# A change to a kernel

A Trainium2 kernel in raw Bass. Each change is traced through the code before it is run; then its result is given, and at the end why.

## The inputs

From the reference program:

~~~python
kernel_name = 'mk_sandwich_d1_jaxref_r2_320b6b'
_drawn_inputs = setup_inputs
def setup_inputs(seed: int=0):
    np.random.seed(seed)
    _w = jnp.asarray
    def _L0_attn_setup():
        import jax, jax.numpy as jnp
        import numpy as np
        D_MODEL = 512
        NUM_HEADS = 16
        HEAD_DIM = D_MODEL // NUM_HEADS
        ALPHA = 1.0
        key = jax.random.key(seed)
        ks = jax.random.split(key, 9)
        B, T, D = (2, 1024, D_MODEL)
        s = 1.0 / np.sqrt(D)
        inp = {'x': jax.random.normal(ks[0], (B, T, D), dtype=jnp.float32), 'Wq': jax.random.uniform(ks[1], (D, D), jnp.float32, -s, s), 'bq': jax.random.uniform(ks[2], (D,), jnp.float32, -s, s), 'Wk': jax.random.uniform(ks[3], (D, D), jnp.float32, -s, s), 'bk': jax.random.uniform(ks[4], (D,), jnp.float32, -s, s), 'Wv': jax.random.uniform(ks[5], (D, D), jnp.float32, -s, s), 'bv': jax.random.uniform(ks[6], (D,), jnp.float32, -s, s), 'Wo': jax.random.uniform(ks[7], (D, D), jnp.float32, -s, s), 'bo': jax.random.uniform(ks[8], (D,), jnp.float32, -s, s)}
        return inp
    _L0_attn_in = _L0_attn_setup()
    def _L0_ffn_setup():
        import jax, jax.numpy as jnp
        import numpy as np
        IN_FEATURES = 512
        ACT_BITS = 4
        def _hadamard(size: int) -> np.ndarray:
            h = np.array([[1.0]], dtype=np.float64)
            while h.shape[0] < size:
                h = np.block([[h, h], [h, -h]])
            return (h / np.sqrt(size)).astype(np.float32)
        def _quantize_activations(x, bits=ACT_BITS):
            pos = 2 ** (bits - 1) - 1
            neg = 2 ** (bits - 1)
            scale = jnp.clip(jnp.max(jnp.abs(jax.lax.stop_gradient(x)), axis=-1, keepdims=True), 1e-05) / pos
            q = jnp.clip(jnp.round(x / scale), -neg, pos) * scale
            return x + jax.lax.stop_gradient(q - x)
        def _ternary_quantize_ste(w):
            scale = jnp.clip(jnp.mean(jnp.abs(jax.lax.stop_gradient(w)), axis=1, keepdims=True), 1e-05)
            n = w / scale
            tern = jnp.where(n > 0.5, 1.0, jnp.where(n < -0.5, -1.0, 0.0))
            q = tern * scale
            return w + jax.lax.stop_gradient(q - w)
        key = jax.random.key(seed)
        k1, k2 = jax.random.split(key)
        x = jax.random.normal(k1, (8, 4096, IN_FEATURES), dtype=jnp.float32)
        bound = 1.0 / np.sqrt(IN_FEATURES)
        weight = jax.random.uniform(k2, (512, IN_FEATURES), dtype=jnp.float32, minval=-bound, maxval=bound)
        return {'x': x, 'weight': weight}
    _L0_ffn_in = _L0_ffn_setup()
    _d = {'L0_attn_x': _L0_attn_in['x'], 'L0_attn_Wq': _L0_attn_in['Wq'], 'L0_attn_bq': _L0_attn_in['bq'], 'L0_attn_Wk': _L0_attn_in['Wk'], 'L0_attn_bk': _L0_attn_in['bk'], 'L0_attn_Wv': _L0_attn_in['Wv'], 'L0_attn_bv': _L0_attn_in['bv'], 'L0_attn_Wo': _L0_attn_in['Wo'], 'L0_attn_bo': _L0_attn_in['bo'], 'L0_ffn_weight': _L0_ffn_in['weight']}
    _x0 = _d['L0_attn_x']
    _d['L0_attn_x'] = jax.random.normal(jax.random.fold_in(jax.random.key(seed), 1), (8, 1024, 512), dtype=_x0.dtype)
    del _x0
    return _d
def setup_inputs(seed=0):
    import zlib
    import numpy as np
    out = dict(_drawn_inputs(seed))
    spreads = {}
    factors = {}
    for name, (base, spread) in spreads.items():
        noise = np.random.default_rng([zlib.crc32(name.encode()), seed]).standard_normal(out[name].shape)
        drawn = base * np.exp(spread * noise) if base else spread * noise
        out[name] = jnp.asarray(drawn.astype(out[name].dtype))
    for name, factor in factors.items():
        out[name] = (out[name] * factor).astype(out[name].dtype)
    return out
~~~

## The kernel

This version passes the check below. Parts that the changes do not touch are left out, as marked.

~~~python
from contextlib import ExitStack
import concourse.bass as bass
from concourse import mybir
P = 128
B, T, D = 8, 1024, 512
NH, HD = 16, 32
TT = T // P
KC = D // P
HALF = T // 2
EPS = 1e-5
QMAX = 7.0
ROUND = 1.5 * 2.0 ** 23
SCALE = float(HD) ** -0.5
HAD = float(D) ** -0.5
LOW = -3.0e38
PRIME = 1
SX, SW = 2.0 ** 4, 2.0 ** 6
SQ = SX * SW
SS = SQ * SQ
# ... lines 20 to 24 left out
SPAN, DEPTH = 16.9, 8.0
MEAN, VARIANCE = 1.0, (2.0 ** -2, 2.0 ** 12)
TP = 2
W2 = TP * P
STEPS = B * T // W2
# ... lines 30 to 47 left out
AX_X = mybir.AxisListType.X
AX_XY = mybir.AxisListType.XY
def until(eng, sem, value):
    if value > 0:
        eng.wait_ge(sem, value)
def fast_path(nc, x, wqT, wkT, wvT, woT, bq, bk, bv, bo, wff, had16, identity, window, ident16,
              rows_const, headsel, bias_cols, out, flag_sb):
    with ExitStack() as ctx:
        def sb(name, shape, dt):
            return ctx.enter_context(nc.sbuf_tensor("f_" + name, shape, dt))
        def sem(name):
            return ctx.enter_context(nc.semaphore("f_" + name))
        def ps(name):
            return ctx.enter_context(nc.psum_tensor("f_" + name, [P, D], F32))
# ... lines 62 to 66 left out
        def bank(kind, i=0):
            return ps_job[place_of(kind, i)]
# ... lines 69 to 78 left out
        V = [sb(f"V{i}", [P, TP, D], F32) for i in range(2)]
        Vmix = [sb(f"Vmix{i}", [P, TP, D], F32) for i in range(3)]
        PT = [sb(f"PT{i}", [P, 4, W2], F32) for i in range(2)]
# ... lines 82 to 91 left out
        bias = sb("bias", [P, 4, KC], F32)
        xin = [sb(f"xin{i}", [P, TP, D], F32) for i in range(2)]
        y = sb("y", [P, TP, D], F32)
        x1 = [sb(f"x1{i}", [P, TP, D], F32) for i in range(2)]
        z = sb("z", [P, TP, D], F32)
        folded_x = sb("folded_x", [P, TP, D], F32)
# ... lines 98 to 104 stand in the diff
        rmax = sb("rmax", [P, 2, 2 * NH], F32)
        mh = sb("mh", [P, P], F16)
        mrow = sb("mrow", [4 * NH, P], F16)
        small = sb("small", [P, 64], F32)
        nmax = sb("nmax", [P, STEPS], F32)
        mmin = sb("mmin", [P, STEPS], F32)
        guard = sb("guard", [P, 16], F32)
# ... lines 112 to 122 stand in the diff
        ffcol = small[:, 46:62].rearrange("p (a c) -> p a c", c=KC)
        minus_half = sb("minus_half", [P, TP], F32)
# ... lines 125 to 131 stand in the diff
        vo_in = [sem(f"vo_in{i}") for i in range(2)]
# ... lines 133 to 136 left out
        pool_consts = sem("pool_consts")
# ... lines 138 to 151 left out
        xn_made = sem("xn_made")
# ... lines 153 to 158 stand in the diff
        first_log = sem("first_log")
        first_guess = sem("first_guess")
        first_step = sem("first_step")
        front_step = sem("front_step")
# ... lines 163 to 192 left out
        xres_in = [sem(f"xres_in{i}") for i in range(2)]
# ... lines 194 to 203 stand in the diff
        x2h_made = sem("x2h_made")
        x2l_made = sem("x2l_made")
        h_product = sem("h_product")
        qinv_made = sem("qinv_made")
        rounded = sem("rounded")
        q_made = sem("q_made")
        q_turned = sem("q_turned")
# ... lines 211 to 218 stand in the diff
        out_done = sem("out_done")
        guard_step = sem("guard_step")
# ... lines 221 to 225 left out
        fftern = x1[0][:].bitcast(BF16).rearrange("p a n -> p (a n)").rearrange("p (c n) -> p c n", n=D)
# ... lines 227 to 231 left out
        def tern_bank(c):
            return bank("tern", c // 2)[:, c % 2 * W2:(c % 2 + 1) * W2].bitcast(BF16)
        def has(s):
            return 0 <= s < STEPS
# ... lines 236 to 245 left out
        def stack_piece(n, part, r):
            which = ((0, 2), (0, 3), (1, 2))[part]
# ... lines 248 to 251 left out
        def _(sp):
# ... lines 253 to 358 left out
            last = STEPS - 1
# ... lines 360 to 367 left out
        def _(pool):
            nc.gpsimd.memset(ones[:], 1.0 / SQ).then_inc(pool_consts, 1)
            nc.gpsimd.memset(minus_half[:], -0.5).then_inc(pool_consts, 1)
            nc.gpsimd.memset(round_col[:], ROUND).then_inc(pool_consts, 1)
# ... lines 372 to 388 stand in the diff
                for odd in range(2):
# ... lines 390 to 393 left out
            def heads_low(s, g):
                pool.wait_ge(OTh_made, 4 * s + g + 1)
                nc.gpsimd.tensor_tensor(OT[s % 2][1][:, g, :], o32[:, g % 2, :], OT[s % 2][0][:, g, :],
                                        ALU.subtract).then_inc(OTl_made, 1)
            def square_of(n, pair):
                pool.wait_ge(qk_high, 8 * n + 4 * pair + 4)
                until(pool, norms_product, n)
# ... lines 401 to 403 left out
            def finish_out(k):
                for t in range(TP):
                    pool.wait_ge(z_normed, TP * k + t + 1)
                    nc.gpsimd.tensor_tensor(z[:, t, :], z[:, t, :], x1[k % 2][:, t, :],
# ... lines 408 to 414 stand in the diff
            pool.wait_ge(qk_low, 8)
            for r in range(4):
                pool.dma_start(*stack_piece(0, 2, r)).then_inc(first_stacked, 16)
            for s in range(STEPS - 1):
                n, m, k = s + 1, s + 2, s - 1
                square_of(n, 0)
# ... lines 421 to 438 stand in the diff
                    heads_low(s, 1)
# ... lines 440 to 443 left out
            last = STEPS - 1
# ... lines 445 to 472 stand in the diff
                nc.scalar.activation(W[n][0][:, chunks], wstage[i][:, chunks], ACT.Copy,
# ... lines 474 to 478 left out
            def first_root():
                act.wait_ge(f_veps_made, 1)
                nc.scalar.activation(f_rstd, f_veps, ACT.Ln).then_inc(first_log, 1)
                act.wait_ge(first_log, 1)
                nc.scalar.activation(f_rstd, f_rstd, ACT.Exp, scale=-0.5).then_inc(first_guess, 1)
            def sum_ff():
                act.wait_ge(ff_in, 16)
                for c in range(KC):
                    nc.scalar.activation(fftmp[:, c, :], ffstage[:, c, :], ACT.Abs,
                                         accum_out=ffcol[:, 0, c:c + 1]).then_inc(ff_abs, 1)
# ... lines 489 to 495 left out
            def front_norm(m, t):
                act.wait_ge(f_off_made, m + 1)
                nc.scalar.activation(xin[m % 2][:, t, :], xin[m % 2][:, t, :], ACT.Identity, bias=f_off[:, t:t + 1],
                                     scale=f_rstd[:, t:t + 1]).then_inc(xn_made, 1)
# ... lines 500 to 503 left out
            def qk_high_part(n, g):
# ... lines 505 to 512 left out
                for m in range(2):
                    nc.scalar.activation(stage[:, 2 * m, g, :], bank("qk", g)[:, m * W2:(m + 1) * W2], ACT.Identity,
                                         bias=bias[:, m, g:g + 1]).then_inc(qk_high, 1)
# ... lines 516 to 525 left out
            def exps(s, g, half):
                act.wait_ge(keyed, 2 * (4 * s + g) + half + 1)
                until(act, pv_done, 4 * s + g - 1)
                dst, src = PT[g % 2][:, 2 * half:2 * half + 2, :], ps_st[half][:].rearrange("p (r n) -> p r n", r=2)
                if s % PER:
                    nc.scalar.activation(dst, src, ACT.Exp, scale=1.0 / SS).then_inc(expd, 1)
                else:
                    nc.scalar.activation(dst[0:SUB, :, 0:SUB], src[0:SUB, :, 0:SUB], ACT.Exp, scale=1.0 / SS)
                    nc.scalar.activation(dst[:, :, SUB:W2], src[:, :, SUB:W2], ACT.Exp,
                                         scale=1.0 / SS).then_inc(expd, 1)
            def invert(s, g):
                act.wait_ge(pv_done, 4 * s + g + 1)
                until(act, o32_made, 4 * s + g - 1)
# ... lines 539 to 542 left out
            def heads_high(s, g):
                act.wait_ge(o32_made, 4 * s + g + 1)
                nc.scalar.activation(OT[s % 2][0][:, g, :], o32[:, g % 2, :],
# ... lines 546 to 560 stand in the diff
                nc.scalar.activation(qT[:, t], bank("q", t)[:, 0:D // 2].bitcast(BF16).rearrange("p (c n) -> p c n", c=KC),
                                     ACT.Copy).then_inc(qT_made, 1)
            def norm_z(k):
                act.wait_ge(z_cols, k + 1)
                for t in range(TP):
                    nc.scalar.activation(z[:, t, :], z[:, t, :], ACT.Identity, bias=z_off[:, t:t + 1],
                                         scale=z_mul[:, t:t + 1]).then_inc(z_normed, 1)
            first_root()
            front_norm(0, 0)
# ... lines 570 to 575 left out
            front_norm(1, 0)
            front_norm(1, 1)
# ... lines 578 to 588 left out
            for s in range(STEPS - 1):
# ... lines 590 to 594 left out
                keep_max(s)
# ... lines 596 to 601 stand in the diff
                    round_levels(k - 1, 0)
                if has(m):
                    front_norm(m, 1)
# ... lines 605 to 610 stand in the diff
                    keep_ffscale()
                    keep_tern()
                if has(m):
                    front_high(m)
                exps(s, 1, 0)
                exps(s, 1, 1)
                if has(k - 1):
                    round_levels(k - 1, 1)
                    level(k - 1, 1)
                    keep_q(k - 1, 0)
                invert(s, 0)
# ... lines 622 to 639 left out
            last = STEPS - 1
            keep_max(last)
# ... lines 642 to 647 stand in the diff
            round_levels(last - 2, 1)
            keep_q(last - 2, 0)
            exps(last, 1, 0)
            exps(last, 1, 1)
# ... lines 652 to 664 left out
            norm_z(last - 2)
# ... lines 666 to 671 stand in the diff
            level(last - 1, 1)
            keep_q(last - 1, 0)
            keep_q(last - 1, 1)
# ... lines 675 to 680 stand in the diff
            level(last, 1)
            keep_q(last, 0)
            keep_q(last, 1)
            norm_z(last)
        @block.vector
        def _(dve):
            fsteps, bsteps = [0], [0]
            def qk_weights_low(i, half):
                dve.wait_ge(w_high, 2 * i + half + 1)
                n, chunks = "qk"[i], slice(2 * half, 2 * half + 2)
                nc.vector.scalar_tensor_tensor(W[n][1][:, chunks], wstage[i][:, chunks], WSCALE[n], W[n][0][:, chunks],
                                               ALU.mult, ALU.subtract).then_inc(w_low, 1)
            def vo_weights_low(i):
                dve.wait_ge(w_high, 5 + i)
                n = "vo"[i]
                nc.vector.scalar_tensor_tensor(W[n][1][:], wstage[2 + i], WSCALE[n], W[n][0][:],
                                               ALU.mult, ALU.subtract).then_inc(w_low, 1)
            def scale_bias():
                dve.wait_ge(bias_in, 16)
                nc.vector.tensor_reduce(guard[:, 4:5], bias[:, 0:3], AX_XY, ALU.max,
                                        apply_absolute_value=True).then_inc(bias_step, 1)
                nc.vector.tensor_reduce(guard[:, 5:6], bias[:, 3], AX_X, ALU.max,
                                        apply_absolute_value=True).then_inc(bias_step, 1)
# ... lines 704 to 710 left out
            def weight_guard(i):
# ... lines 712 to 714 left out
                nc.vector.tensor_reduce(guard[:, i:i + 1], W[n][0][:], AX_XY, ALU.max,
                                        apply_absolute_value=True).then_inc(bias_step, 1)
# ... lines 717 to 730 left out
            def ternary():
# ... lines 732 to 740 left out
                for c in range(KC):
                    step(nc.vector.tensor_scalar(fftmp[:, c, :], ffstage[:, c, :], ffcol[:, 3, c:c + 1], None,
                                                 ALU.is_lt))
                    step(nc.vector.scalar_tensor_tensor(fftern[:, c, :], ffstage[:, c, :], ffcol[:, 2, c:c + 1],
                                                        fftmp[:, c, :], ALU.is_gt, ALU.subtract))
# ... lines 746 to 749 left out
            def fold_bias():
                dve.wait_ge(bo_in, 16)
                dve.wait_ge(bv_product, 1)
                nc.vector.tensor_tensor(bo_bc[:], bank("bv")[:], bo_bc[:], ALU.add).then_inc(bo_folded, 1)
            def fnote(ins):
                fsteps[0] += 1
                ins.then_inc(front_step, 1)
            def note(ins):
                bsteps[0] += 1
                ins.then_inc(back_step, 1)
            def settled():
                dve.wait_ge(back_step, bsteps[0])
            def front_stats(m):
# ... lines 763 to 777 stand in the diff
                until(dve, x_turned, 32 * m)
                nc.vector.scalar_tensor_tensor(xl[:], xin[m % 2][:], SX, xh[:], ALU.mult,
                                               ALU.subtract).then_inc(xl_made, 1)
            def qk_low_part(n, g):
                dve.wait_ge(qk_high, 8 * n + 2 * g + 2)
                if g == 0:
                    until(dve, stacked, stacked_by(n))
                    if n == 1:
                        dve.wait_ge(first_stacked, 16 * 4)
                for m in range(2):
                    nc.vector.scalar_tensor_tensor(stage[:, 2 * m + 1, g, :], bank("qk", g)[:, m * W2:(m + 1) * W2],
                                                   bias[:, m, g:g + 1], stage[:, 2 * m, g, :], ALU.add,
                                                   ALU.subtract).then_inc(qk_low, 1)
            def keep_norms(n):
                dve.wait_ge(norms_product, n + 1)
                nc.vector.tensor_reduce(nmax[:, n:n + 1], bank("norms")[:], AX_X, ALU.max).then_inc(norms_kept, 1)
            def maxima(n, i):
# ... lines 795 to 797 left out
                nc.vector.tensor_reduce(rmax[:, n % 2, SLOTS * i:SLOTS * i + SLOTS],
                                        score_bank(n, i)[:, 0:SLOTS * BW].rearrange("q (i k) -> q i k", k=BW),
                                        AX_X, ALU.max).then_inc(max_found, 1)
            def split_max(n):
                dve.wait_ge(max_found, 4 * n + 4)
                nc.vector.tensor_reduce(mmin[:, n:n + 1], rmax[:, n % 2, :], AX_X, ALU.min).then_inc(min_found, 1)
                until(dve, max_turned, n)
# ... lines 805 to 807 left out
                nc.vector.scalar_tensor_tensor(mh[:, 2 * NH:4 * NH], rmax[:, n % 2, :], -1.0 / SQ,
                                               mh[:, 0:2 * NH], ALU.mult, ALU.subtract)\
                  .then_inc(max_parts, 1)
            def normalise(s, g):
                dve.wait_ge(inverse_made, 4 * s + g + 1)
                until(dve, OTl_made, 4 * s + g - 1)
# ... lines 814 to 817 left out
                                        ALU.mult).then_inc(o_error, 1)
# ... lines 819 to 830 stand in the diff
                if k == 0 and t == 0:
                    dve.wait_ge(bo_folded, 1)
                nc.vector.scalar_tensor_tensor(y[:, t, :], bank("y", t)[:], -1.0 / (SQ * SW), bo_bc[:],
# ... lines 834 to 848 stand in the diff
                nc.vector.tensor_tensor(y[:, t, 0:W2], left, right, ALU.add).then_inc(halved, 1)
                nc.vector.tensor_tensor(y[:, t, W2:D], left, right, ALU.subtract).then_inc(halved, 1)
            def fold_again(k, t):
                dve.wait_ge(halved, 2 * (TP * k + t) + 2)
                until(dve, x2l_made, TP * (k - 1) + t + 1)
                quarters = y[:, t, :].rearrange("p (h q n) -> p h q n", h=2, q=2)
                turned = folded_x[:, t, :].rearrange("p (h q n) -> p h q n", h=2, q=2)
# ... lines 856 to 868 stand in the diff
                nc.vector.scalar_tensor_tensor(x2l[:, t, :], folded_x[:, t, :], SX, x2h[:, t, :], ALU.mult,
                                               ALU.subtract).then_inc(x2l_made, 1)
# ... lines 871 to 884 stand in the diff
                if k == 0 and t == 0:
                    dve.wait_ge(ffscale_kept, 1)
                if t == 0:
# ... lines 888 to 908 stand in the diff
            qk_weights_low(0, 1)
            qk_weights_low(1, 0)
            qk_weights_low(1, 1)
# ... lines 912 to 918 stand in the diff
            qk_low_part(0, 2)
# ... lines 920 to 928 left out
            for s in range(STEPS - 1):
# ... lines 930 to 936 left out
                if has(m):
# ... lines 938 to 945 stand in the diff
                qk_low_part(n, 3)
# ... lines 947 to 972 left out
                normalise(s, 1)
# ... lines 974 to 989 stand in the diff
            find_scale(last - 2, 1)
# ... lines 991 to 1000 left out
            fold(last - 1, 1)
# ... lines 1002 to 1012 stand in the diff
            y_out(last, 1)
# ... lines 1014 to 1020 left out
            scale_out(last - 1, 0)
# ... lines 1022 to 1035 stand in the diff
                ins.then_inc(guard_step, 1)
                dve.wait_ge(guard_step, gs[0])
            dve.wait_ge(norms_kept, STEPS)
            for i in range(2):
                rows = slice(i * 64, (i + 1) * 64)
                judged(nc.vector.tensor_reduce(guard[rows, 6 + i:7 + i], nmax[rows, :], AX_X, ALU.max))
# ... lines 1042 to 1069 stand in the diff
                    if kc % 2 == 0:
# ... lines 1071 to 1075 left out
            def spread_ffscale():
                claim("ffscale", 0, 0)
                pe.wait_ge(ff_step, FF_STEPS)
                for c in range(KC):
                    mm = pe.matmul(bank("ffscale")[:, c * P:(c + 1) * P], whole_ones, z[:, 0, c * P:(c + 1) * P],
# ... lines 1081 to 1345 left out
def general_path(nc, x, wqT, wkT, wvT, woT, bq, bk, bv, bo, wff, hadamard, identity, decay, maskT, rank3, out):
    with ExitStack() as ctx:
        def sb(name, shape, dt):
            return ctx.enter_context(nc.sbuf_tensor("g_" + name, shape, dt))
        def sem(name):
            return ctx.enter_context(nc.semaphore("g_" + name))
        bank = ctx.enter_context(nc.psum_tensor("g_bank", [P, 2 * T], F32))
        headout = ctx.enter_context(nc.psum_tensor("g_headout", [P, T], F32))
        sums = ctx.enter_context(nc.psum_tensor("g_sums", [P, T], F32))
# ... lines 1355 to 1371 left out
        X = sb("X", [P, TT, D], F32)
# ... lines 1373 to 1376 left out
        V = sb("V", [P, TT, D], F32)
        OT = sb("OT", [P, KC, T], F32)
        PT = sb("PT", [P, 2, T], F32)
        recip = sb("recip", [P, T], F32)
        norm = sb("norm", [P, 2, D], F32)
        q16 = V[:, 0:TT // 2, :].bitcast(BF16).rearrange("p a n -> p (a n)").rearrange("p (t n) -> p t n", n=D)
        qT = OT[:, 0:KC // 2, :].bitcast(BF16).rearrange("p a n -> p (a n)").rearrange("p (c n) -> p c n", n=T)
        bnst = sb("bnst", [P, TT, 6], F32)
        mv = sb("mv", [P, TT, 2], F32)
        veps = sb("veps", [P, TT], F32)
        rstd = sb("rstd", [P, TT], F32)
        minus_half = sb("minus_half", [P, TT], F32)
# ... lines 1389 to 1391 left out
        qinv = sb("qinv", [P, TT], F32)
# ... lines 1393 to 1395 left out
        pool_consts = sem("pool_consts")
# ... lines 1397 to 1480 left out
        def _(act):
# ... lines 1482 to 1485 left out
            for c in range(KC):
                if c >= 2:
                    act.wait_ge(ff_sums, c - 1)
                nc.scalar.activation(PT[:, c % 2, 0:D], Y[:, c, :], ACT.Abs,
                                     accum_out=ffcol[:, 0, c:c + 1]).then_inc(ff_sums, 1)
# ... lines 1491 to 1498 left out
            with act.Fori(0, B) as b:
# ... lines 1500 to 1505 left out
                for m in range(2):
                    for c in range(KC):
                        for half in range(2):
                            n = first["qk"] + (m * KC + c) * 2 + half
                            keep(n, (QT, KT)[m][:, c, half * HALF:(half + 1) * HALF], slot(n), ACT.Identity,
                                 bias=(bqs[:, c:c + 1] if m == 0 else bqk[:, 1, c:c + 1]),
# ... lines 1512 to 1534 left out
        def _(dve):
# ... lines 1536 to 1555 left out
            with dve.Fori(0, B) as b:
                STEPS = 4 * (2 * TT) + 2 * TT + 6 * TT + 3 + TT
                step = [0]
                def note(ins):
                    step[0] += 1
                    ins.then_inc(dve_step, 1)
                def settled():
                    dve.wait_ge(dve_step, b * STEPS + step[0])
                def take_wait():
                    dve.sem_inc(dve_waited, 1)
                def statistics(src):
                    for t in range(TT):
                        note(nc.vector.bn_stats(bnst[:, t, :], src[:, t, :]))
                    settled()
                    take_wait()
                    for t in range(TT):
                        note(nc.vector.bn_aggr(mv[:, t, :], bnst[:, t, :]))
                    settled()
# ... lines 1574 to 1807 left out
    K, S = 2.0 ** 15, 2.0 ** 5
# ... lines 1809 to 1863 left out
~~~

## The check

Each version is built for the chip and then run in the instruction-level simulator with its race detector on. The run must end, and the outputs must be finite and agree with the reference within bounds. A version can fail by a data race, a semaphore race, a deadlock, NaN or inf, wrong values, a read of memory that it has not written, or a refusal by the build. The simulator fills memory that was never written with NaN and refuses most reads of bytes that still belong to an earlier tile.

## Change 1, to the kernel above

~~~diff
--- before.py
+++ after.py
@@ -98,7 +98,8 @@
         ident = x1[1][:, 0, 0:P]
         x2T = (sb("x2Th", [P, TP, KC, P], F16), sb("x2Tl", [P, TP, KC, P], F16))
         x2h, x2l = sb("x2h", [P, TP, D], F16), sb("x2l", [P, TP, D], F16)
-        q16 = x2h[:].bitcast(BF16)
+        q16 = sb("q16", [P, TP, D], BF16)
+        unread = sb("unread", [P, TP, D], BF16)
         qT = sb("qT", [P, TP, KC, P], BF16)
         o32 = sb("o32", [P, 2, W2], F32)
         inverse = sb("inverse", [P, 2, W2], F32)
@@ -112,11 +113,13 @@
         guard2 = sb("guard2", [P, 16], F32)
         def col(n, w=TP):
             return small[:, n:n + w]
-        f_mv = small[:, 0:4].rearrange("p (t s) -> p t s", s=2)
+        f_mv = sb("f_mv", [P, STEPS, TP, 2], F32)
         f_veps, f_rstd, f_off = col(4), col(6), col(18)
         y_mv = small[:, 8:12].rearrange("p (t s) -> p t s", s=2)
-        y_veps, y_rstd, y_off = col(12), col(14), (col(16), col(20))
-        x_mv = sb("x_mv", [P, STEPS, TP, 2], F32)
+        y_veps, y_rstd = col(12), col(14)
+        y_off = sb("y_off", [P, STEPS, TP], F32)
+        x_ss = sb("x_ss", [P, STEPS, TP], F32)
+        qsquare = col(16)
         z_mv = small[:, 26:30].rearrange("p (t s) -> p t s", s=2)
         z_veps, z_mul, z_off = col(30), col(34), col(36)
         amax, level_size, qinv, qeps = col(38), col(40), col(42), col(44)
@@ -125,7 +128,7 @@
         round_col = sb("round_col", [P, 1], F32)
         unround_col = sb("unround_col", [P, 1], F32)
         fst = sb("fst", [P, TP, 6], F32)
-        bst = sb("bst", [P, 3, TP, 6], F32)
+        bst = sb("bst", [P, 2, TP, 6], F32)
         consts_in = sem("consts_in")
         rows_in = [sem(f"rows_in{i}") for i in range(3)]
         qk_half_in = [[sem(f"qk_half_in{i}{half}") for half in range(2)] for i in range(2)]
@@ -153,6 +156,8 @@
         xh_made = sem("xh_made")
         xl_made = sem("xl_made")
         x_turned = sem("x_turned")
+        f_stats_made = sem("f_stats_made")
+        f_turned_sign = sem("f_turned_sign")
         f_veps_made = sem("f_veps_made")
         f_rstd_made = sem("f_rstd_made")
         f_off_made = sem("f_off_made")
@@ -194,10 +199,13 @@
         back_step = sem("back_step")
         y_product = sem("y_product")
         y_made = sem("y_made")
+        y_stats_made = sem("y_stats_made")
+        y_turned_sign = sem("y_turned_sign")
         y_veps_made = sem("y_veps_made")
+        y_off_made = sem("y_off_made")
         y_rstd_made = sem("y_rstd_made")
         x1_made = sem("x1_made")
-        x_stats_made = sem("x_stats_made")
+        x_squared = sem("x_squared")
         halved = sem("halved")
         folded = sem("folded")
         x2_turned = [sem(f"x2_turned{t}") for t in range(TP)]
@@ -211,8 +219,10 @@
         qT_made = sem("qT_made")
         f_product = sem("f_product")
         z_made = sem("z_made")
-        z_veps_made = sem("z_veps_made")
-        z_rstd_made = sem("z_rstd_made")
+        z_stats_made = sem("z_stats_made")
+        qsquare_made = sem("qsquare_made")
+        qeps_made = sem("qeps_made")
+        z_step = sem("z_step")
         z_cols = sem("z_cols")
         z_normed = sem("z_normed")
         out_made = sem("out_made")
@@ -372,17 +382,49 @@
             nc.gpsimd.memset(unround_col[:], -ROUND).then_inc(pool_consts, 1)
             nc.gpsimd.memset(whole_ones, 1.0).then_inc(pool_consts, 1)
             nc.gpsimd.memset(mh[:, 4 * NH:P], 0.0).then_inc(pool_consts, 1)
-            pool.wait_ge(pool_consts, 6)
+            nc.gpsimd.memset(q16[:], 0.0).then_inc(pool_consts, 1)
+            pool.wait_ge(pool_consts, 7)
             pool.dma_start(bo_bc[:], bo.partition_broadcast(P)).then_inc(bo_in, 16)
-            def front_root(m):
+            def front_columns(m):
+                pool.wait_ge(f_stats_made, TP * m + TP)
+                until(pool, xn_made, TP * m)
+                nc.gpsimd.tensor_scalar(f_veps, f_mv[:, m, :, 1], EPS, None, ALU.add).then_inc(f_veps_made, 1)
+                nc.gpsimd.tensor_scalar(f_off, f_mv[:, m, :, 0], -1.0, None, ALU.mult).then_inc(f_turned_sign, 1)
                 pool.wait_ge(f_veps_made, m + 1)
                 nc.gpsimd.tensor_tensor(f_rstd, f_veps, minus_half[:], ALU.pow).then_inc(f_rstd_made, 1)
-            def y_root(k):
+                pool.wait_ge(f_turned_sign, m)
+                pool.wait_ge(f_rstd_made, m + 1)
+                nc.gpsimd.tensor_tensor(f_off, f_off, f_rstd, ALU.mult).then_inc(f_off_made, 1)
+            def y_columns(k):
+                pool.wait_ge(y_stats_made, TP * k + TP)
+                until(pool, x1_made, TP * k)
+                nc.gpsimd.tensor_scalar(y_veps, y_mv[:, :, 1], EPS, None, ALU.add).then_inc(y_veps_made, 1)
+                nc.gpsimd.tensor_scalar(y_off[:, k, :], y_mv[:, :, 0], -1.0, None, ALU.mult).then_inc(y_turned_sign, 1)
                 pool.wait_ge(y_veps_made, k + 1)
                 nc.gpsimd.tensor_tensor(y_rstd, y_veps, minus_half[:], ALU.pow).then_inc(y_rstd_made, 1)
-            def z_root(k):
-                pool.wait_ge(z_veps_made, k + 1)
-                nc.gpsimd.tensor_tensor(z_mul, z_veps, minus_half[:], ALU.pow).then_inc(z_rstd_made, 1)
+                pool.wait_ge(y_turned_sign, k + 1)
+                pool.wait_ge(y_rstd_made, k + 1)
+                nc.gpsimd.tensor_tensor(y_off[:, k, :], y_off[:, k, :], y_rstd, ALU.mult).then_inc(y_off_made, 1)
+            def z_columns(k):
+                pool.wait_ge(qinv_made, TP * k + TP)
+                pool.wait_ge(x_squared, TP * k + TP)
+                nc.gpsimd.tensor_scalar(qeps, x_ss[:, k, :], EPS * (SX * D) ** 2, EPS / D, ALU.add,
+                                        ALU.mult).then_inc(z_step, 1)
+                nc.gpsimd.tensor_tensor(qsquare, qinv, qinv, ALU.mult).then_inc(qsquare_made, 1)
+                pool.wait_ge(z_step, 4 * k + 1)
+                pool.wait_ge(qsquare_made, k + 1)
+                nc.gpsimd.tensor_tensor(qeps, qeps, qsquare, ALU.mult).then_inc(qeps_made, 1)
+                pool.wait_ge(qeps_made, k + 1)
+                pool.wait_ge(z_stats_made, TP * k + TP)
+                nc.gpsimd.tensor_tensor(z_veps, z_mv[:, :, 1], qeps, ALU.add).then_inc(z_step, 1)
+                pool.wait_ge(z_step, 4 * k + 2)
+                until(pool, z_normed, TP * k)
+                nc.gpsimd.tensor_tensor(z_mul, z_veps, minus_half[:], ALU.pow).then_inc(z_step, 1)
+                pool.wait_ge(z_step, 4 * k + 3)
+                nc.gpsimd.tensor_tensor(z_off, z_mv[:, :, 0], z_mul, ALU.mult).then_inc(z_step, 1)
+                pool.wait_ge(z_step, 4 * k + 4)
+                pool.wait_ge(y_off_made, k + 1)
+                nc.gpsimd.tensor_tensor(z_off, y_off[:, k, :], z_off, ALU.subtract).then_inc(z_cols, 1)
             def clear_future(s, g):
                 pool.wait_ge(expd, 2 * (4 * s + g) + 2)
                 tiles = PT[g % 2][:].rearrange("p r (t c) -> p r t c", c=P)
@@ -408,7 +450,7 @@
                                             ALU.add).then_inc(out_made, 1)
                 pool.wait_ge(out_made, TP * k + TP)
                 pool.dma_start(rows_of(out, k), z[:]).then_inc(out_done, 16)
-            front_root(1)
+            front_columns(1)
             square_of(0, 0)
             square_of(0, 1)
             pool.wait_ge(w_low, 4)
@@ -421,18 +463,18 @@
                 if has(k):
                     heads_low(k, 3)
                 if has(m):
-                    front_root(m)
+                    front_columns(m)
                 if has(n):
                     square_of(n, 1)
                 if has(s):
                     clear_future(s, 0)
                     clear_future(s, 1)
                 if has(k):
-                    y_root(k)
+                    y_columns(k)
                 if has(s):
                     clear_future(s, 2)
                 if has(k - 1):
-                    z_root(k - 1)
+                    z_columns(k - 1)
                 if has(s):
                     clear_future(s, 3)
                     heads_low(s, 0)
@@ -445,28 +487,28 @@
             heads_low(last - 1, 3)
             clear_future(last, 0)
             clear_future(last, 1)
-            y_root(last - 1)
+            y_columns(last - 1)
             clear_future(last, 2)
             heads_low(last, 0)
             clear_future(last, 3)
-            z_root(last - 2)
+            z_columns(last - 2)
             heads_low(last, 1)
             heads_low(last, 2)
             heads_low(last, 3)
             finish_out(last - 2)
-            y_root(last)
-            z_root(last - 1)
+            y_columns(last)
+            z_columns(last - 1)
             finish_out(last - 1)
-            z_root(last)
+            z_columns(last)
             finish_out(last)
-            pool.wait_ge(guard_step, 8)
+            pool.wait_ge(guard_step, 9)
             nc.gpsimd.partition_all_reduce(guard2[:], guard[:], P, bass.bass_isa.ReduceOp.max)\
               .then_inc(guard_spread, 1)
             pool.wait_ge(out_done, 16 * STEPS)
         @block.scalar
         def _(act):
             nc.scalar.preload_act_table_set("natural_log_exp_and_others")
-            act.wait_ge(pool_consts, 6)
+            act.wait_ge(pool_consts, 7)
             def qk_weights_high(i, half):
                 act.wait_ge(qk_half_in[i][half], 16)
                 n, chunks = "qk"[i], slice(2 * half, 2 * half + 2)
@@ -546,15 +588,22 @@
                                      ACT.Copy).then_inc(OTh_made, 1)
             def x2_high(k, t):
                 act.wait_ge(folded, 2 * (TP * k + t) + 2)
-                until(act, q_turned, TP * (k - 1) + t + 1)
+                until(act, x2_turned[t], 32 * k)
                 nc.scalar.activation(x2h[:, t, :], folded_x[:, t, :], ACT.Copy, scale=SX).then_inc(x2h_made, 1)
+            def square_sum(k, t):
+                act.wait_ge(h_product, TP * k + t + 1)
+                nc.scalar.activation(unread[:, t, 1:D], bank("h", t)[:, 1:D], ACT.Square,
+                                     accum_out=x_ss[:, k, t:t + 1]).then_inc(x_squared, 1)
             def round_levels(k, t):
                 act.wait_ge(qinv_made, TP * k + t + 1)
-                nc.scalar.activation(bank("h", t)[:], bank("h", t)[:], ACT.Identity, bias=round_col[:],
+                act.wait_ge(x_squared, TP * k + t + 1)
+                nc.scalar.activation(bank("h", t)[:, 1:D], bank("h", t)[:, 1:D], ACT.Identity, bias=round_col[:],
                                      scale=qinv[:, t:t + 1]).then_inc(rounded, 1)
             def level(k, t):
                 act.wait_ge(rounded, TP * k + t + 1)
-                nc.scalar.activation(q16[:, t, :], bank("h", t)[:], ACT.Identity, bias=unround_col[:]).then_inc(q_made, 1)
+                until(act, q_turned, TP * (k - 1) + t + 1)
+                nc.scalar.activation(q16[:, t, 1:D], bank("h", t)[:, 1:D], ACT.Identity,
+                                     bias=unround_col[:]).then_inc(q_made, 1)
             def keep_q(k, t):
                 act.wait_ge(q_turned, TP * k + t + 1)
                 until(act, f_product, TP * (k - 1) + t + 1)
@@ -596,6 +645,8 @@
                 if has(k):
                     heads_high(k, 3)
                 qk_high_part(n, 2)
+                if has(k - 1):
+                    square_sum(k - 1, 0)
                 if has(m):
                     front_norm(m, 0)
                 if has(k - 1):
@@ -605,6 +656,7 @@
                 qk_high_part(n, 3)
                 if has(k - 1):
                     level(k - 1, 0)
+                    square_sum(k - 1, 1)
                 exps(s, 0, 0)
                 exps(s, 0, 1)
                 if s == 0:
@@ -642,6 +694,8 @@
             invert(last - 1, 3)
             heads_high(last - 1, 3)
             exps(last, 0, 0)
+            square_sum(last - 2, 0)
+            square_sum(last - 2, 1)
             round_levels(last - 2, 0)
             level(last - 2, 0)
             exps(last, 0, 1)
@@ -666,6 +720,8 @@
             invert(last, 3)
             heads_high(last, 2)
             heads_high(last, 3)
+            square_sum(last - 1, 0)
+            square_sum(last - 1, 1)
             round_levels(last - 1, 0)
             level(last - 1, 0)
             round_levels(last - 1, 1)
@@ -675,6 +731,8 @@
             x2_high(last, 0)
             x2_high(last, 1)
             norm_z(last - 1)
+            square_sum(last, 0)
+            square_sum(last, 1)
             round_levels(last, 0)
             level(last, 0)
             round_levels(last, 1)
@@ -763,15 +821,15 @@
                 dve.wait_ge(xin_in[m % 2], (m // 2 + 1) * 16)
                 for t in range(TP):
                     fnote(nc.vector.bn_stats(fst[:, t, :], xin[m % 2][:, t, :]))
-                until(dve, xn_made, TP * m)
                 dve.wait_ge(front_step, fsteps[0])
                 for t in range(TP):
-                    fnote(nc.vector.bn_aggr(f_mv[:, t, :], fst[:, t, :]))
-                dve.wait_ge(front_step, fsteps[0])
-                nc.vector.tensor_scalar(f_veps, f_mv[:, :, 1], EPS, None, ALU.add).then_inc(f_veps_made, 1)
-            def front_offset(m):
-                dve.wait_ge(f_rstd_made, m + 1)
-                nc.vector.scalar_tensor_tensor(f_off, f_mv[:, :, 0], -1.0, f_rstd, ALU.mult, ALU.mult)\
+                    nc.vector.bn_aggr(f_mv[:, m, t, :], fst[:, t, :]).then_inc(f_stats_made, 1)
+            def first_variance():
+                dve.wait_ge(f_stats_made, TP)
+                nc.vector.tensor_scalar(f_veps, f_mv[:, 0, :, 1], EPS, None, ALU.add).then_inc(f_veps_made, 1)
+            def first_offset():
+                dve.wait_ge(f_rstd_made, 1)
+                nc.vector.scalar_tensor_tensor(f_off, f_mv[:, 0, :, 0], -1.0, f_rstd, ALU.mult, ALU.mult)\
                   .then_inc(f_off_made, 1)
             def front_low(m):
                 dve.wait_ge(xh_made, m + 1)
@@ -819,12 +877,9 @@
                 dve.wait_ge(o_error, 4 * s + g + 1)
                 nc.vector.scalar_tensor_tensor(o32[:, g % 2, :], inverse[:, g % 2, :], 2.0, heads,
                                                ALU.subtract, ALU.mult).then_inc(o32_made, 1)
-            def statistics(which, src, mv):
+            def statistics(which, src):
                 for t in range(TP):
                     note(nc.vector.bn_stats(bst[:, which, t, :], src[:, t, :]))
-                settled()
-                for t in range(TP):
-                    note(nc.vector.bn_aggr(mv[:, t, :], bst[:, which, t, :]))
                 settled()
             def y_out(k, t):
                 dve.wait_ge(y_product, TP * k + t + 1)
@@ -834,15 +889,16 @@
                                                ALU.mult, ALU.add).then_inc(y_made, 1)
             def y_stats(k):
                 dve.wait_ge(y_made, TP * k + TP)
-                statistics(0, y, y_mv)
-                nc.vector.tensor_scalar(y_veps, y_mv[:, :, 1], EPS, None, ALU.add).then_inc(y_veps_made, 1)
+                statistics(0, y)
+                until(dve, y_off_made, k)
+                for t in range(TP):
+                    nc.vector.bn_aggr(y_mv[:, t, :], bst[:, 0, t, :]).then_inc(y_stats_made, 1)
             def residual(k):
                 dve.wait_ge(y_rstd_made, k + 1)
                 dve.wait_ge(xres_in[k % 2], 16 * (k // 2) + 16)
                 for t in range(TP):
                     nc.vector.scalar_tensor_tensor(x1[k % 2][:, t, :], y[:, t, :], y_rstd[:, t:t + 1],
                                                    x1[k % 2][:, t, :], ALU.mult, ALU.add).then_inc(x1_made, 1)
-                note(nc.vector.scalar_tensor_tensor(y_off[k % 2], y_mv[:, :, 0], -1.0, y_rstd, ALU.mult, ALU.mult))
             def fold(k, t):
                 dve.wait_ge(x1_made, TP * k + t + 1)
                 left, right = x1[k % 2][:, t, 0:W2], x1[k % 2][:, t, W2:D]
@@ -856,13 +912,6 @@
                 left, right = quarters[:, :, 0], quarters[:, :, 1]
                 nc.vector.tensor_tensor(turned[:, :, 0], left, right, ALU.add).then_inc(folded, 1)
                 nc.vector.tensor_tensor(turned[:, :, 1], left, right, ALU.subtract).then_inc(folded, 1)
-            def x_stats(k):
-                dve.wait_ge(x1_made, TP * k + TP)
-                for t in range(TP):
-                    note(nc.vector.bn_stats(bst[:, 1, t, :], x1[k % 2][:, t, :]))
-                settled()
-                for t in range(TP):
-                    nc.vector.bn_aggr(x_mv[:, k, t, :], bst[:, 1, t, :]).then_inc(x_stats_made, 1)
             def x2_low(k, t):
                 dve.wait_ge(x2h_made, TP * k + t + 1)
                 until(dve, x2_turned[t], 32 * k)
@@ -871,14 +920,11 @@
             def find_scale(k, t):
                 a, q, i = (c[:, t:t + 1] for c in (amax, level_size, qinv))
                 dve.wait_ge(h_product, TP * k + t + 1)
-                dve.wait_ge(x_stats_made, TP * k + t + 1)
-                sums = bank("h", t)[:, 0:1]
-                note(nc.vector.scalar_tensor_tensor(sums, x_mv[:, k, t, 0:1], -D * SX, sums, ALU.mult, ALU.add))
-                settled()
-                note(nc.vector.tensor_reduce(a, bank("h", t)[:], AX_X, ALU.max, apply_absolute_value=True))
+                note(nc.vector.tensor_reduce(a, bank("h", t)[:, 1:D], AX_X, ALU.max, apply_absolute_value=True))
                 settled()
                 note(nc.vector.tensor_scalar(q, a, 1e-5, 1.0 / QMAX, ALU.max, ALU.mult))
                 settled()
+                until(dve, qsquare_made, k)
                 nc.vector.reciprocal(i, q).then_inc(qinv_made, 1)
             def scale_out(k, t):
                 dve.wait_ge(f_product, TP * k + t + 1)
@@ -888,21 +934,15 @@
                     until(dve, out_done, 16 * k)
                 nc.vector.tensor_tensor(z[:, t, :], bank("f", t)[:], ffscale_bc[:], ALU.mult).then_inc(z_made, 1)
             def z_stats(k):
-                dve.wait_ge(qinv_made, TP * k + TP)
-                note(nc.vector.scalar_tensor_tensor(qeps, x_mv[:, k, :, 1], EPS, qinv, ALU.add, ALU.mult))
-                settled()
-                note(nc.vector.scalar_tensor_tensor(qeps, qeps, EPS * (SX / HAD) ** 2, qinv, ALU.mult, ALU.mult))
                 dve.wait_ge(z_made, TP * k + TP)
-                statistics(2, z, z_mv)
-                nc.vector.tensor_tensor(z_veps, z_mv[:, :, 1], qeps, ALU.add).then_inc(z_veps_made, 1)
-            def z_columns(k):
-                dve.wait_ge(z_rstd_made, k + 1)
-                note(nc.vector.tensor_tensor(z_off, z_mv[:, :, 0], z_mul, ALU.mult))
-                settled()
-                nc.vector.tensor_tensor(z_off, y_off[k % 2], z_off, ALU.subtract).then_inc(z_cols, 1)
+                statistics(1, z)
+                until(dve, z_cols, k)
+                for t in range(TP):
+                    nc.vector.bn_aggr(z_mv[:, t, :], bst[:, 1, t, :]).then_inc(z_stats_made, 1)
             front_stats(0)
+            first_variance()
             refine_root()
-            front_offset(0)
+            first_offset()
             first_norm(1)
             front_low(0)
             qk_weights_low(0, 0)
@@ -912,7 +952,6 @@
             scale_bias()
             front_stats(1)
             qk_low_part(0, 0)
-            front_offset(1)
             qk_low_part(0, 1)
             vo_weights_low(0)
             front_low(1)
@@ -938,8 +977,6 @@
                     front_stats(m)
                 if has(k - 1):
                     find_scale(k - 1, 0)
-                if has(m):
-                    front_offset(m)
                 qk_low_part(n, 2)
                 if has(k - 1):
                     find_scale(k - 1, 1)
@@ -974,16 +1011,12 @@
                 maxima(n, 0)
                 maxima(n, 1)
                 keep_norms(n)
-                if has(k - 1):
-                    z_columns(k - 1)
                 if has(k):
                     x2_low(k, 1)
                 maxima(n, 2)
                 maxima(n, 3)
                 split_max(n)
                 normalise(s, 2)
-                if has(k):
-                    x_stats(k)
             last = STEPS - 1
             normalise(last - 1, 3)
             find_scale(last - 2, 0)
@@ -1002,11 +1035,9 @@
             fold_again(last - 1, 1)
             x2_low(last - 1, 0)
             normalise(last, 1)
-            z_columns(last - 2)
             x2_low(last - 1, 1)
             normalise(last, 2)
             normalise(last, 3)
-            x_stats(last - 1)
             y_out(last, 0)
             find_scale(last - 1, 0)
             find_scale(last - 1, 1)
@@ -1022,14 +1053,11 @@
             scale_out(last - 1, 1)
             x2_low(last, 1)
             z_stats(last - 1)
-            z_columns(last - 1)
-            x_stats(last)
             find_scale(last, 0)
             find_scale(last, 1)
             scale_out(last, 0)
             scale_out(last, 1)
             z_stats(last)
-            z_columns(last)
             gs = [0]
             def judged(ins):
                 gs[0] += 1
@@ -1042,28 +1070,33 @@
             dve.wait_ge(min_found, STEPS)
             judged(nc.vector.tensor_reduce(guard[:, 8:9], mmin[:], AX_X, ALU.min))
             judged(nc.vector.tensor_scalar(guard[:, 8:9], guard[:, 8:9], -1.0, None, ALU.mult))
-            dve.wait_ge(x_stats_made, TP * STEPS)
-            judged(nc.vector.tensor_reduce(guard[:, 9:10], x_mv[:, :, :, 0], AX_XY, ALU.max,
+            dve.wait_ge(f_stats_made, TP * STEPS)
+            judged(nc.vector.tensor_reduce(guard[:, 9:10], f_mv[:, :, :, 0], AX_XY, ALU.max,
                                            apply_absolute_value=True))
-            judged(nc.vector.tensor_reduce(guard[:, 10:11], x_mv[:, :, :, 1], AX_XY, ALU.max))
-            judged(nc.vector.tensor_reduce(guard[:, 11:12], x_mv[:, :, :, 1], AX_XY, ALU.min))
+            dve.wait_ge(y_off_made, STEPS)
+            judged(nc.vector.tensor_reduce(guard[:, 12:13], y_off[:], AX_XY, ALU.max,
+                                           apply_absolute_value=True))
+            dve.wait_ge(x_squared, TP * STEPS)
+            judged(nc.vector.tensor_reduce(guard[:, 10:11], x_ss[:], AX_XY, ALU.max))
+            judged(nc.vector.tensor_reduce(guard[:, 11:12], x_ss[:], AX_XY, ALU.min))
             judged(nc.vector.tensor_scalar(guard[:, 11:12], guard[:, 11:12], -1.0, None, ALU.mult))
             dve.wait_ge(guard_spread, 1)
             g1, passed = guard2[0:1, :], guard[0:1, :]
             judged(nc.vector.tensor_scalar(passed[:, 0:4], g1[:, 0:4], WSPAN[1], None, ALU.is_le))
             judged(nc.vector.tensor_scalar(passed[:, 4:8], g1[:, 0:4], WSPAN[0], None, ALU.is_ge))
             judged(nc.vector.tensor_scalar(passed[:, 8:10], g1[:, 4:6], BMAX, None, ALU.is_le))
-            judged(nc.vector.tensor_tensor(g1[:, 12:13], g1[:, 6:7], g1[:, 7:8], ALU.mult))
-            judged(nc.vector.tensor_scalar(passed[:, 10:11], g1[:, 12:13], (SPAN * SS) ** 2, None, ALU.is_le))
+            judged(nc.vector.tensor_tensor(g1[:, 13:14], g1[:, 6:7], g1[:, 7:8], ALU.mult))
+            judged(nc.vector.tensor_scalar(passed[:, 10:11], g1[:, 13:14], (SPAN * SS) ** 2, None, ALU.is_le))
             judged(nc.vector.tensor_scalar(passed[:, 11:12], g1[:, 8:9], DEPTH * SS, None, ALU.is_le))
+            judged(nc.vector.tensor_tensor(g1[:, 9:10], g1[:, 9:10], g1[:, 12:13], ALU.add))
             judged(nc.vector.tensor_scalar(passed[:, 12:13], g1[:, 9:10], MEAN, None, ALU.is_le))
-            judged(nc.vector.tensor_scalar(passed[:, 13:14], g1[:, 10:11], VARIANCE[1], None, ALU.is_le))
-            judged(nc.vector.tensor_scalar(passed[:, 14:15], g1[:, 11:12], -VARIANCE[0], None, ALU.is_le))
+            judged(nc.vector.tensor_scalar(passed[:, 13:14], g1[:, 10:11], VARIANCE[1] * (SX * D) ** 2, None, ALU.is_le))
+            judged(nc.vector.tensor_scalar(passed[:, 14:15], g1[:, 11:12], -VARIANCE[0] * (SX * D) ** 2, None, ALU.is_le))
             judged(nc.vector.tensor_reduce(g1[:, 0:1], passed[:, 0:15], AX_X, ALU.min))
             judged(nc.vector.tensor_scalar(flag_sb[:], g1[:, 0:1], -1.0, 1.0, ALU.mult, ALU.add))
         @block.tensor
         def _(pe):
-            pe.wait_ge(pool_consts, 6)
+            pe.wait_ge(pool_consts, 7)
             def turn_tern():
                 pe.wait_ge(ff_step, 3 + 2 * KC)
                 for kc in range(KC):
~~~

### Trace

1. Hunks in order.
   - q16 gets its own SBUF tile instead of aliasing x2h, and `unread` is new.
   - f_mv becomes [P, STEPS, TP, 2]. y_off becomes [P, STEPS, TP]. x_ss replaces x_mv. qsquare takes small[16:18]. bst drops from three slots to two.
   - Semaphores are added for statistics, signs, y_off, squares, qsquare, qeps and z_step. x_stats_made, z_veps_made and z_rstd_made go.
   - Pool gains a q16 memset (pool_consts 7) and front_columns, y_columns and z_columns.
   - ACT gains square_sum and uses columns 1:D. x2_high waits on x2_turned.
   - DVE loses x_stats, z_columns, front_offset and the mean correction in find_scale. The guard gains one reduction.

2. Space. STEPS is 8*1024/256 = 32. q16 and unread add 2048 bytes per partition each. f_mv at 512 matches the removed x_mv. y_off and x_ss add 256 each, and bst loses 48. Growth is about 4.5 KB; the total cannot be formed from the printed lines.

3. Does the new algebra hold? The old qeps is (var+EPS)*EPS*SX²*D*qinv². The unnormalised Hadamard output scaled by SX, without column 0, has square sum SX²*D*D*var. Then `(x_ss + EPS*(SX*D)**2)*(EPS/D)` is (var+EPS)*SX²*D*EPS, and multiplying by qsquare gives the old value. Column 0 formerly became the sum minus D*SX*mean, about zero. It is now the memset zero in q16, since level writes only `1:D`. Values agree.

4. Is q16 column 0 written before PE reads it? Pool makes seven increments, and PE and ACT both wait `pool_consts, 7`. level(k,t) waits q_turned for k-1 before rewriting. x2_high(k) waits x2_turned[t] >= 32*k, the count x2_low already uses. The alias is gone, so dropping x2_high's q_turned wait loses nothing.

5. front_columns counts. First trip m=1: f_stats_made 4, xn_made 2. DVE's first_variance gave f_veps_made 1, and Pool brings it to 2. f_turned_sign has no increment for m=0, so m=1 brings it to 1 and the wait is for m = 1. m=2 gives 2 and the last, m=31, gives 31. Each wait covers its own write. f_off's overwrite follows the xn_made wait, so front_norm's read of the previous value is over.

6. y_columns, k=0: y_stats_made 2, y_veps_made 1, y_turned_sign 1, y_rstd_made 1, y_off_made 1. At k=31 the waits are 64, 62 on x1_made, 32, 32, 32. DVE rewrites y_mv only after `until(dve, y_off_made, k)`, which follows both Pool reads. y_rstd is rewritten after x1_made TP*k, so residual(k-1) has finished.

7. z_columns, k=0: z_step goes 1, 2, 3, 4 for qeps, z_veps, z_mul and z_off; k=31 goes 125 to 128. The waits 4k+1 to 4k+4 match. z_mul and z_off change after z_normed TP*k. qsquare for k is written after qinv_made. The reciprocal for k waits qsquare_made k, so Pool's qinv read for k-1 is over.

8. Could that new wait deadlock? In iteration s, find_scale(s-2) needs qsquare of s-3, which Pool issued in iteration s-1. That call needs qinv and squares of s-3, both issued earlier. In the tail, find_scale(last) needs z_columns(last-1), whose qsquare precedes its z_stats wait; y_stats(last) has to precede it on DVE, at an unseen line. No cycle appears.

9. Were the self-waits in statistics lost? bn_aggr no longer increments back_step. bst[:,1] is refilled by z_stats(k+1) after scale_out(k+1,0) waited out_done 16*(k+1). That goes back through finish_out(k), z_normed and z_cols to z_stats_made. bst[:,0] is refilled after residual waited y_rstd_made. Both reuses are covered.

10. Guard count. Two nmax reductions, two on column 8, then columns 9, 12, 10, 11 and the negation make nine; Pool waits 9. The product moves to g1 column 13, leaving 12 free for the y_off sum. Closed by `pool.wait_ge(guard_step, 9)`.

11. square_sum reads PSUM. Its lines are `act.wait_ge(h_product, TP * k + t + 1)` and then an ACT Square over `bank("h", t)[:, 1:D]`. Who else reads that bank then? find_scale on DVE waits the same `h_product, TP * k + t + 1` and reduces the same `bank("h", t)[:, 1:D]`. Does either wait for the other? find_scale's only new wait is qsquare_made k, which concerns step k-1. square_sum waits neither qinv_made nor back_step. Formerly the first ACT touch of that bank was round_levels, behind `qinv_made`, which follows the DVE reduction.

12. Trips by hand.
   - s=2 (step 0, t=0): h_product 1 releases both engines. ACT reaches square_sum(0,0) after qk_high_part(n,2), and DVE reaches find_scale(0,0) after front_stats(m). These are separate queues.
   - Middle, s=16 (step 14): both wait 29.
   - Last, step 31: ACT issues square_sum(last,0) after norm_z(last-1), and DVE issues find_scale(last,0) after z_stats(last-1); both wait 63.
   
   No printed edge orders any pair.

13. Do two reads matter? Each ps tensor is [P, D] F32, that is 2 KiB and one bank, across all four quadrants. The Trainium skill's PSUM page says ScalarE-read with VectorE-read on one bank and quadrant raises PSUM_COLLISION in every measured overlap, and that colliding readers mostly get wrong data. The printed cross-engine readers elsewhere are ordered: qk_low_part waits for both of its group's qk_high increments, and normalise waits inverse_made.

14. After the pair, round_levels waits both qinv_made and x_squared, so the in-place write is safe from both readers. Only the two reads are open. PE's claim and the place of h_product(k-1,1) relative to scores are left out, so the earlier square_sum(k-1,1) cannot be fully placed.

15. Weighing. Pool chains, counts, algebra and buffer reuse close. The unordered ACT and DVE reads of bank h are the one printed fault and recur at every step, first at step 0. The forecast is a PSUM bank conflict between square_sum and find_scale. The doubt is whether the detector counts read against read; if not, the version likely passes.

Verdict before the run: it fails with a data race (chance of passing: 45 in 100).

### Result

The version failed with a data race.

~~~text
PsumBankConflict: PSUM bank conflict (core 0): Activation READ(f_job0) and the earlier DVE READ(f_job0) both use PSUM bank 4, partitions 0-31, and nothing orders them: the earlier instruction is DVE instruction #160 and engine Activation is only synchronized with DVE instructions through #153.
Prior Instruction I-7743 : DVE TensorReduce wait:S[f_h_product]>=1 out=[dt.float32@f_small_set+38:[[64, 128], [1, 1]]] in=[dt.float32@f_job0_set+1:[[512, 128], [1, 511]]] op=AluOpType.max axis=AxisListType.X apply_absolute_value=True  update:S[f_back_step]++1
Current Instruction I-3938 : ACT Activation wait:S[f_h_product]>=1 out=[dt.bfloat16@f_unread_set+1:[[1024, 128], [1, 511]], dt.float32@f_x_ss_set:[[64, 128], [1, 1]]] in=[dt.float32@f_job0_set+1:[[512, 128], [1, 511]], 0, 1, 0] func=ActivationFunctionType.Square  update:S[f_x_squared]++1
~~~

## Trying a fix

Step 11 found this: the ACT Square #I-3938 reading f_job0 is square_sum, and the DVE TensorReduce #I-7743 is find_scale, both released by f_h_product at 1. The repair must order the two reads; qinv_made follows the reduction and already gates round_levels.

~~~diff
--- before.py
+++ after.py
@@ -592,5 +592,5 @@
                 nc.scalar.activation(x2h[:, t, :], folded_x[:, t, :], ACT.Copy, scale=SX).then_inc(x2h_made, 1)
             def square_sum(k, t):
-                act.wait_ge(h_product, TP * k + t + 1)
+                act.wait_ge(qinv_made, TP * k + t + 1)
                 nc.scalar.activation(unread[:, t, 1:D], bank("h", t)[:, 1:D], ACT.Square,
                                      accum_out=x_ss[:, k, t:t + 1]).then_inc(x_squared, 1)
~~~

The reciprocal behind qinv_made runs after the reduction has settled, so the Square starts after DVE's read, at every step. The risk is deadlock: ACT now waits earlier. find_scale needs only qsquare of the preceding step, and in the tail both its calls stand together, so no cycle appears. Left-out lines or a second fault in the new Pool chains could still fail it, which seems less likely. Chance of passing: 83 in 100.

The patched version passed the check.

The run confirms that the two reads are now ordered and that the earlier wait on ACT does not deadlock; the patched version was not run on a chip. The patch cures the fault and keeps the change, but gives up the overlap of ACT's squares with DVE's reduction and the two small operations behind it. The forecast's "needs only qsquare of the preceding step" is false: `find_scale` also waits `h_product`, TP * k + t + 1.

## Why change 1 failed

The PSUM page of the Trainium skill gives the rule: two engines on one bank and quadrant must be ordered, reads against reads included. By that page, overlapping reads on a chip raise `PSUM_COLLISION` and mostly return wrong data, so a chip run would be harmed whenever the two overlap. Before change 1, ACT's first printed touch of `bank("h", t)` at a step was `round_levels`, which the reciprocal's `qinv_made` held behind `settled()` on the reduction.

The trace in hindsight. The forecast before the failing run was right. Steps 11 and 12 decided it, and step 12's counts 1, 29 and 63 recompute. The result settles the doubt in step 15, "whether the detector counts read against read": it does. Step 8 rested partly on an unseen `y_stats(last)` line, and step 14 left PE's `claim` and the placing of `square_sum(k-1,1)` open. The patched version ended and passed, so in the simulator none of these hid a deadlock or a second fault.

To carry over. When a change adds a second engine's read of a PSUM bank, check that a semaphore orders it against the other engine's accesses of that bank and quadrant, reads included; both waiting on the same producing matmul orders neither.
